# A change to a kernel

A Trainium2 kernel in raw Bass. Each change is traced through the code before it is run; then its result is given, and at the end why.

## The inputs

From the reference program:

~~~python
kernel_name = 'mk_flamingo_gated_d2_seqx_r8_ba0e2f'
~~~

The reference program's inputs, by name, type and shape:

~~~text
x: float32 [8, 56, 128]
ctx_1024: float32 [8, 1500, 128]
g_xattn: float32 [2]
g_ffn: float32 [2]
L0_ffn_w_q: float32 [128, 1024]
L0_ffn_keys: float32 [8, 32, 2, 64]
L0_ffn_w_down: float32 [8192, 128]
L0_ffn_w_up: float32 [8192, 128]
L1_xattn_Wq: float32 [128, 128]
L1_xattn_bq: float32 [128]
L1_xattn_Wk: float32 [128, 128]
L1_xattn_bk: float32 [128]
L1_xattn_Wv: float32 [128, 128]
L1_xattn_bv: float32 [128]
L1_xattn_Wo: float32 [128, 128]
L1_xattn_bo: float32 [128]
L1_ffn_W_router: float32 [128, 8]
L1_ffn_b_router: float32 [8]
L1_ffn_W1: float32 [8, 128, 512]
L1_ffn_b1: float32 [8, 512]
L1_ffn_W2: float32 [8, 512, 128]
L1_ffn_b2: float32 [8, 128]
~~~

## The kernel

This version passes the check below. Parts that the changes do not touch are left out, as marked.

~~~python
from contextlib import ExitStack
import concourse.bass as bass
from concourse import mybir
ALU = mybir.AluOpType
ACT = mybir.ActivationFunctionType
AX_X = mybir.AxisListType.X
F32 = mybir.dt.float32
BF16 = mybir.dt.bfloat16
F16 = mybir.dt.float16
I32 = mybir.dt.int32
U32 = mybir.dt.uint32
P = 128
BIG = 1.0e20
# ... lines 14 to 21 stand in the diff
    LB = P // NB
    C = 100
    NS = NI // C
    assert NS * C == NI and NS < LB and D == P
    BS = LB * (NJ + NS - 2)
    assert NI <= 2048
    STEPS = NJ + NS - 1
    PADJ = NS - 1
    JW = NJ + PADJ
    SLOT = C + 1
# ... lines 32 to 35 left out
    NPIECE = NI // PIECE
    SPP = PIECE // C
    PAIRS = NB // 2
    UN = NPIECE * PAIRS
    J64 = P // 2
    SQ_RING, D_RING = 3, 3
# ... lines 42 to 53 stand in the diff
    NCH = -(-NI // P)
    VT, VTW = NH // 2, 2 * DH + 1
    VW = VT * VTW
    UNITS = NH // 2 * NPIECE
    PRODUCTS = ((0, 0), (1, 0), (2, 0), (0, 2), (0, 1), (1, 1))
    NPR = len(PRODUCTS) * 2 * DH
    KPIECE = 375
    KPB = NI // KPIECE
    NKP = NB * KPB
# ... lines 63 to 69 left out
    NE, F = W1.shape[0], W1.shape[2]
    FC = F // P
    TT = TOK // 4
# ... lines 73 to 76 left out
    CODES = [(k * TB, TB) for k in range(NTB - 1)] + [(STEPS - TB, TB - 1), (STEPS - 1, 1)]
    NCODES = len(CODES)
    TILES = (range(3), range(3, 4))
    assert CUT % NJ == 0
    with ExitStack() as ctx:
        def sb(name, shape, dt=F32):
            return ctx.enter_context(nc.sbuf_tensor(name, shape, dt))
        def sem(name):
            return ctx.enter_context(nc.semaphore(name))
# ... lines 86 to 105 stand in the diff
        rise = [work[:, (4 + a) * N_B:(5 + a) * N_B] for a in range(2)]
        left = [work[:, 6 * N_B + a * N_B // 2:6 * N_B + (a + 1) * N_B // 2].bitcast(F16) for a in range(2)]
        rises = work[:, 7 * N_B:7 * N_B + N_B // 2].bitcast(F16)
# ... lines 109 to 113 left out
        def later(rows, n, dt=F32):
            nonlocal taken
            words = n if dt == F32 else -(-n // 2)
            ap = work[0:rows, taken:taken + words]
            taken += words
            assert taken <= 10 * N_B + TB * SLOT
            return ap if dt == F32 else ap.bitcast(dt)
# ... lines 121 to 125 left out
        xm2 = jump[:, o_xm:o_xm + NB * J64].rearrange("p (b j) -> p b j", b=NB)
        xn2 = jump[:, o_xm + NB * J64:o_xm + 2 * NB * J64].rearrange("p (b j) -> p b j", b=NB)
# ... lines 128 to 134 stand in the diff
        ones = sb("ones", [P, P])
# ... lines 136 to 154 left out
        Pm = R[0:C, 0:2 * NS * 2 * NJ].rearrange("c (r s n) -> c r s n", r=2, s=NS)
# ... lines 156 to 166 left out
        xnT = sb("xnT", [P, TOK])
        epsc = sb("epsc", [P, 1])
        pad0 = sb("pad0", [P, 1])
# ... lines 170 to 180 stand in the diff
        ixs = sb("ixs", [TT, 4, 2 * NHK])
        score = sb("score", [TT, 4, NHK])
# ... lines 183 to 204 stand in the diff
        nmx = sb("nmx", [2 * NJ, NH // 2])
        npart = sb("npart", [2 * NJ, NH // 2, 3], BF16)
        identb = later(P, P, BF16)
        Osb = arena[:, o_att + 6 * HQ:o_att + 6 * HQ + 4 * NJ].rearrange("p (a m q) -> p a m q", a=2, m=2)
        both = arena[:, o_att + 6 * HQ:o_att + 6 * HQ + 8 * NJ]
        assert o_att + 6 * HQ + 8 * NJ <= N_DIST + N_NAT + N_JUMP + N_R
# ... lines 211 to 217 stand in the diff
        nd = later(P, 4 * NJ).rearrange("p (a n) -> p a n", a=2)
        mk = sb("mk", [P, 2])
        mku = sb("mku", [P, 1])
        sel = later(P, P)
        mk2 = sb("mk2", [P, 1])
# ... lines 223 to 243 stand in the diff
        s_mw = sem("mean_weights_ready")
        s_xmz = sem("query_pads_zeroed")
        s_nat2 = [sem(f"nat_loaded{b}") for b in range(NB)]
# ... lines 247 to 260 left out
        s_turn = sem("distances_turned")
# ... lines 262 to 264 left out
        s_dt = sem("distances_by_lane")
        s_dtc = sem("distances_by_lane_copied")
        s_scan = sem("column_scanned")
        s_rise = sem("rises_ready")
# ... lines 269 to 272 left out
        s_hit = sem("hit_ready")
        s_hop = sem("hop_ready")
        s_z = sem("hops_placed")
        s_eb = sem("hops_spread")
        s_ebc = sem("hops_spread_copied")
        s_ex = sem("rows_summed")
# ... lines 279 to 282 left out
        s_out = sem("out_stored")
# ... lines 284 to 294 stand in the diff
        s_ql = sem("query_parts_laid")
        s_qpa = sem("query_parts_copied_by_act")
# ... lines 297 to 306 stand in the diff
        s_xnk = sem("tokens_transposed")
# ... lines 308 to 311 left out
        s_gath = [sem(f"rows_gathered{t}") for t in range(4)]
        s_hcol = sem("expert_dots_ready")
# ... lines 314 to 321 stand in the diff
        s_vc = sem("values_copied")
# ... lines 323 to 365 left out
        def _(sp):
# ... lines 367 to 375 stand in the diff
                sp.dma_start(key_parts[n // KPB, :, :, i:i + KPIECE].rearrange("x p i -> p x i"),
# ... lines 377 to 423 stand in the diff
            load_key_parts(2)
            for b in range(3, NB):
                sp.wait_ge(s_s2, NCH * (b - 2))
                load_key_parts(b)
            sp.wait_ge(s_s2, NCH * (NB - NB % 3))
            sp.dma_start(W1s, W1.rearrange("e d f -> d e f")).then_inc(s_w12, 16)
            sp.dma_start(W2s, W2.rearrange("e (c p) d -> p (e c) d", p=P)).then_inc(s_w12, 16)
            sp.wait_ge(s_fc, 1)
            sp.dma_start(out.rearrange("b j d -> (b j) d").rearrange("(t p) d -> p t d", t=4),
                         x_tok[:, :, :]).then_inc(s_out, 16)
            sp.wait_ge(s_out, 16)
        @block.gpsimd
        def _(pool):
# ... lines 437 to 445 left out
            done(nc.gpsimd.iota(twice[:, :], [[1, 2 * SLOT]], base=-int(OFF), channel_multiplier=0,
                                allow_small_or_imprecise_dtypes=True))
            done(nc.gpsimd.iota(rowc2[:, :], [[2 * SLOT, NS]], base=2 - int(OFF), channel_multiplier=2,
                                allow_small_or_imprecise_dtypes=True))
            pool.wait_ge(s_pool, n)
            done(nc.gpsimd.affine_select(out=ident[:, :], in_=ident[:, :], compare_op=ALU.not_equal, fill=1.0,
                                         base=0, pattern=[[-1, P]], channel_multiplier=1))
            done(nc.gpsimd.affine_select(out=first[:, :], in_=first[:, :], compare_op=ALU.not_equal, fill=1.0,
                                         base=0, pattern=[[-LB, NB]], channel_multiplier=1))
            bv_ = blk[:, :].rearrange("p (b s) -> p b s", s=LB)
            done(nc.gpsimd.affine_select(out=bv_, in_=bv_, compare_op=ALU.is_ge, fill=0.0,
                                         base=0, pattern=[[-LB, NB], [0, LB]], channel_multiplier=1))
            pool.wait_ge(s_pool, n)
# ... lines 459 to 466 stand in the diff
            done2(nc.gpsimd.tensor_scalar(mk[:, 0:1], l32[:, :], float(DH), None, ALU.is_lt))
            done2(nc.gpsimd.tensor_scalar(mk2[:, :], l32[:, :], float(2 * DH), None, ALU.is_lt))
# ... lines 469 to 492 stand in the diff
            done2(nc.gpsimd.affine_select(out=identb, in_=identb, compare_op=ALU.not_equal, fill=1.0, base=0,
                                          pattern=[[-1, P]], channel_multiplier=1))
            for t in range(4):
                pool.wait_ge(s_idx, t + 1)
                for h in range(NHK):
                    c = t * NHK + h
# ... lines 499 to 506 stand in the diff
            nc.gpsimd.memset(kp_words[2][NPR:P, :], 1.0 + 0x3F80 / 2.0 ** 23).then_inc(s_one, 1)
            pool.wait_ge(s_one, 2)
            nc.gpsimd.iota(eiota[:, :, :], [[0, 4], [1, NE]], base=-NE, channel_multiplier=0,
                           allow_small_or_imprecise_dtypes=True).then_inc(s_et, 1)
            nc.gpsimd.memset(sele, 0.0).then_inc(s_et, 1)
            for part in range(3):
# ... lines 513 to 519 stand in the diff
                steps += 1
                ins.then_inc(s_nst, 1)
                pool.wait_ge(s_nst, steps)
            half = lambda i: nd[:, i, :]
# ... lines 524 to 540 left out
        def _(act):
# ... lines 542 to 545 left out
            def squares(u):
# ... lines 547 to 549 left out
                nc.scalar.activation(sqT[:, u % SQ_RING, :, :], piece(ctxT, u), ACT.Square).then_inc(s_sq, 1)
            def dist_of(u):
                n, g = u // PAIRS, u % PAIRS
                act.wait_ge(s_turn, u + 1)
# ... lines 554 to 563 left out
            def lane_distances(q):
                act.wait_ge(s_dt, q + 1)
                if q >= 2:
                    act.wait_ge(s_scan, DT_STEPS * (q - 1))
                nc.scalar.activation(dts[:, (q % 2) * PIECE:(q % 2 + 1) * PIECE], ps[q % 2][:, 0:PIECE],
                                     ACT.Copy).then_inc(s_dtc, 1)
            def key_step(n):
                if n < NKP:
                    act.wait_ge(s_kp, n + 1)
                    if n >= KRING:
                        act.wait_ge(s_kd[n % KRING], 16 * (n // KRING))
                    nc.scalar.activation(kq[n % KRING][:, 0, :], ps[KBANKS[n % KRING]][:, 0:KPIECE], ACT.Identity,
                                         bias=cols[:, 1:2]).then_inc(s_kx[0], 1)
                for x in (1, 2):
                    m = n - x
                    if 0 <= m < NKP:
                        act.wait_ge(s_kr[x - 1], m + 1)
                        nc.scalar.activation(kq[m % KRING][:, x, :], ps[KBANKS[m % KRING]][:, 0:KPIECE], ACT.Identity,
                                             bias=cols[:, 1:2]).then_inc(s_kx[x], 1)
            def rise_signs(k):
                act.wait_ge(s_rise, k + 1)
                if k >= 1:
                    act.wait_ge(s_nv, min(k, NTB - 1))
                nc.scalar.activation(rises_of(k), rise[k % 2][:, 0:CODES[k][1] * C], ACT.Sign).then_inc(s_sgn, 1)
            for u in range(UN):
# ... lines 589 to 591 left out
                if u + SQ_RING < UN:
# ... lines 593 to 599 stand in the diff
                for i in KEY_STEPS[k]:
# ... lines 601 to 607 left out
            for n in range(NKP, NKP + 2):
                key_step(n)
# ... lines 610 to 615 stand in the diff
                    if i >= A_RING:
# ... lines 617 to 620 left out
            def path_sums(g):
                act.wait_ge(s_ex, g + 1)
                for par in range(2):
                    nc.scalar.activation(U[64 * par:64 * par + NJ, g, :], ps[SUM_BANK[g]][64 * par:64 * par + NJ, 0:D],
# ... lines 625 to 642 stand in the diff
                nc.scalar.activation(rstd[:, lo:hi], ps[LN_BANK[k]][:, lo:hi], ACT.Sqrt, bias=epsc[:, 0:1]
                                     ).then_inc(s_std, 1)
            for part, tiles in enumerate(TILES):
                deviation(1 + part)
                act.wait_ge(s_xnk, part + 1)
# ... lines 648 to 675 stand in the diff
                act.wait_ge(s_nmt, b + 1)
                nc.scalar.activation(QP[NPR:NPR + 3, :, b, :], maxrows[b % 2], ACT.Copy).then_inc(s_nmc, 1)
            def head_sums(b):
                act.wait_ge(s_pv, NCH * (b + 1))
# ... lines 680 to 687 left out
            def query_rows(half, m, bank):
                act.wait_ge(s_ql, half * NH // 2 + m + 1)
# ... lines 690 to 697 left out
            for b in range(NB):
                for c in range(NCH):
# ... lines 700 to 702 left out
                    rows = min(P, NI - c * P)
# ... lines 704 to 706 left out
                    nc.scalar.activation(
                        Pt[0:rows, g % 2, :].rearrange("p (a n) -> p a n", a=2),
                        banks[0:rows, 2 + 2 * (g % 2):4 + 2 * (g % 2), 0:HQ // 2], ACT.Exp,
                        scale=float(DH) ** -0.5).then_inc(s_exp, 1)
# ... lines 711 to 730 left out
            nc.scalar.activation(wT, ps[2].bitcast(BF16)[0:3 * NE, 0:TOK], ACT.Copy).then_inc(s_wtc, 1)
            for e in range(NE):
# ... lines 733 to 737 left out
                nc.scalar.activation(wBs[:, e % 2, :], ps[3 + e % 2][:, 0:TOK], ACT.Copy).then_inc(s_wbc, 1)
# ... lines 739 to 745 left out
        def _(ve):
# ... lines 747 to 795 left out
            for i, (lo, hi) in enumerate(PAIR_COLS):
                b0, b1 = lo // NJ, hi // NJ
# ... lines 798 to 815 left out
            def d2_of(u):
                ve.wait_ge(s_dot, u + 1)
                if u >= D_RING:
                    ve.wait_ge(s_turn, u - D_RING + 1)
# ... lines 820 to 824 left out
            def memory_layer():
# ... lines 826 to 848 left out
                add_alignment(0)
# ... lines 850 to 856 stand in the diff
                for t in range(1, 4):
# ... lines 858 to 867 left out
                def down(t):
                    ve.wait_ge(s_gath[t], 16 * NHK)
# ... lines 870 to 999 left out
            def expert_layer():
# ... lines 1001 to 1030 left out
                for e in range(NE):
                    ve.wait_ge(s_yu, FC * (e + 1))
                    ve.wait_ge(s_wbc, e + 1)
                    dst = xsq if e == 0 else xc
# ... lines 1035 to 1062 left out
            for t in range(STEPS):
# ... lines 1064 to 1080 left out
                if t == STEPS - 2:
                    rows_not_left(NTB - 2)
                    ve.wait_ge(s_scan, t + 1)
                    ve.wait_ge(s_code, NTB - 2)
# ... lines 1085 to 1087 left out
            ve.wait_ge(s_scan, STEPS)
# ... lines 1089 to 1095 left out
            ve.wait_ge(s_carry, NCODES)
            for t in range(STEPS - 1, 0, -1):
                if t < STEPS - 1:
                    ve.wait_ge(s_hop, STEPS - 1 - t)
                e = e_last[:, 0:1] if t == STEPS - 1 else ps[2][:, t:t + 1]
                nc.vector.scalar_tensor_tensor(
# ... lines 1102 to 1104 left out
                    op0=ALU.is_equal, op1=ALU.mult, accum_out=acc[:, t - 1:t]).then_inc(s_hit, 1)
            ve.wait_ge(s_hop, STEPS - 1)
# ... lines 1107 to 1111 left out
            ve.wait_ge(s_kd[KRING - 1], 16 * len(range(KRING - 1, NKP, KRING)))
            nc.vector.memset(U, 0.0)
            ve.wait_ge(s_eb, 1)
            for half in range(2):
                b0, b1 = half * NB // 2, (half + 1) * NB // 2
                nc.vector.tensor_copy(EB[:, b0:b1, :], ps[half][0:C, 0:NB // 2 * ZW].rearrange(
                    "c (b j) -> c b j", b=NB // 2)).then_inc(s_ebc, 1)
            ve.wait_ge(s_ebc, 2)
            for i in range(NB // 2 * NS):
                g, s = i // NS, i % NS
                if s == 0 and g >= 2:
                    ve.wait_ge(s_ex, g - 1)
# ... lines 1124 to 1134 left out
        def _(pe):
# ... lines 1136 to 1160 left out
            def turn(u):
# ... lines 1162 to 1167 left out
                last.then_inc(s_turn, 1)
# ... lines 1169 to 1183 left out
            def lane_columns(q):
                if q >= 2:
                    pe.wait_ge(s_dtc, q - 1)
                for i in range(DT_STEPS):
                    t = q * DT_STEPS + i
                    src = view(dist[:, :], [[JW - 1, P]], t + PADJ)
                    last = nc.tensor.transpose(ps[q % 2][:, i * C:(i + 1) * C], src, ident[0:C, 0:C])
                last.then_inc(s_dt, 1)
            def keys_of(n):
                if n >= KRING:
                    pe.wait_ge(s_kx[2], n - KRING + 1)
# ... lines 1195 to 1197 left out
            def take_off(n, x):
                pe.wait_ge(s_kx[x], n + 1)
# ... lines 1200 to 1220 left out
            for u in range(1, UN):
                dots(u)
                turn(u - 1)
                if u % PAIRS == 1 and u > 1:
# ... lines 1225 to 1231 stand in the diff
            keys_of(0)
            key_step(0)
            lane_columns(3)
            for k in range(2, NTB):
# ... lines 1236 to 1239 left out
                if k + 2 < NTB:
                    lane_columns(k + 2)
# ... lines 1242 to 1267 stand in the diff
                    pe.wait_ge(s_nat2[2 * g], 16)
                    pe.wait_ge(s_nat2[2 * g + 1], 16)
# ... lines 1270 to 1279 stand in the diff
            def sums_transposed(part):
# ... lines 1281 to 1284 left out
            def tokens(part):
# ... lines 1286 to 1289 left out
                for t in TILES[part]:
                    last = nc.tensor.transpose(ps[4 + part][0:TT, t * D:(t + 1) * D], xnT[:, t * TT:(t + 1) * TT],
                                               ident[:, :])
# ... lines 1293 to 1305 stand in the diff
            mean_of(1)
# ... lines 1307 to 1310 left out
            pe.wait_ge(s_fold_sb, 1)
# ... lines 1312 to 1331 stand in the diff
                    last = nc.tensor.transpose(ps[(1, 6)[part]][:, t * TT:(t + 1) * TT], x_tok[:, t, :],
                                               ident[0:TT, 0:TT])
# ... lines 1334 to 1337 left out
            for part in range(2):
                lo, hi = LN_COLS[3 + part]
                pe.wait_ge(s_xn, 3 + part)
                nc.tensor.matmul(ps[2][:, lo:hi], Wq_sb, xnT[:, lo:hi], start=True, stop=True).then_inc(s_q, 1)
# ... lines 1342 to 1349 left out
            for m in range(NH // 2):
                query_rows(0, m, m)
# ... lines 1352 to 1358 stand in the diff
                for half in range(2):
                    last = nc.tensor.matmul(ps[1][:, lo:hi], WoAB[:, half, :], OAB[:, half, lo:hi],
                                            start=(half == 0), stop=(half == 1))
                last.then_inc(s_wo, 1)
# ... lines 1363 to 1369 stand in the diff
                if k >= ring:
# ... lines 1371 to 1383 left out
            def weigh_values(g):
                b, c = g // NCH, g % NCH
                rows = min(P, NI - c * P)
# ... lines 1387 to 1400 left out
            for m in range(NH // 2):
                if m >= 6:
                    pe.wait_ge(s_qpa, NH // 4 + m - 5)
                query_rows(1, m, m % 6)
            maxima_to_rows(0)
            pe.wait_ge(s_qpa, NH // 4 + NH // 2)
            for b in range(NB):
                pe.wait_ge(s_nmc, b + 1)
                for c in range(NCH):
                    g = b * NCH + c
                    rows = min(P, NI - c * P)
# ... lines 1412 to 1491 left out
            for t in range(4):
# ... lines 1493 to 1502 stand in the diff
    from concourse.bass_utils import run_bass_kernel_spmd
    nc = bacc.Bacc("TRN2", target_bir_lowering=False, num_devices=1)
    laid = dict(inputs)
    ctx = np.asarray(inputs["ctx_1024"])
# ... lines 1507 to 1512 stand in the diff
        a = np.ascontiguousarray(laid[name])
        arrays[f"in_{name}"] = a
        args.append(nc.dram_tensor(f"in_{name}", a.shape, mybir.dt.from_np(a.dtype), kind="ExternalInput").ap())
    shape = np.asarray(inputs["x"]).shape
# ... lines 1517 to 1520 left out
~~~

## The check

Each version is built for the chip and then run in the instruction-level simulator with its race detector on. The run must end, and the outputs must be finite and agree with the reference within bounds. A version can fail by a data race, a semaphore race, a deadlock, NaN or inf, wrong values, a read of memory that it has not written, or a refusal by the build. The simulator fills memory that was never written with NaN and refuses most reads of bytes that still belong to an earlier tile.

## Change 1, to the kernel above

~~~diff
--- before.py
+++ after.py
@@ -14,8 +14,7 @@
 EPS = 1.0e-5
 def view(ap, dims, offset=0):
     return bass.AP(tensor=ap.tensor, offset=ap.offset + offset, ap=[list(ap.ap[0])] + dims)
-def build_gated_layers(nc, x_T, ctx_T, ctx_nat, g_xattn, g_ffn, w_q, keys, w_tab, Wq, bq, Wk, bk, Wv, bv, Wo, bo,
-                       W_router, b_router, W1, b1, W2, b2, out):
+def build_gated_layers(nc, x_T, ctx_T, ctx_nat, g_xattn, g_ffn, weights, fold_w, w_tab, W1, W2, out):
     NB, NJ, D = out.shape
     NI = ctx_T.shape[1] // NB
     TOK = NB * NJ
@@ -42,12 +41,11 @@
     TB = 5
     NTB = STEPS // TB
     assert NTB * TB == STEPS
-    RING = 4
     KRING = 4
-    HOPS_A_LOAD = 10
+    FIRST_VALUE_HOP = 6
     DT_STEPS = PIECE // C
-    NHK, NK = keys.shape[0], keys.shape[1]
-    FOLD = w_q.shape[1]
+    NHK, NK = 8, 32
+    FOLD = fold_w.shape[1] // 3 * 2
     NH = 16
     DH = D // NH
     HQ = NH * NJ
@@ -86,20 +84,28 @@
         banks = ctx.enter_context(nc.psum_tensor("banks", [P, 8, 512], F32))
         ps = [banks[:, i, :] for i in range(8)]
         ctxT = sb("ctxT", [P, NB * NI])
-        N_DIST, N_NAT, N_JUMP, N_R = NB * BS + P, RING * NS * D, NJ * C, (STEPS + 1) * SLOT
+        N_DIST, N_NAT, N_JUMP, N_R = NB * BS + P, 4 * NS * D, NJ * C, (STEPS + 1) * SLOT
         arena = sb("arena", [P, N_DIST + N_NAT + N_JUMP + N_R])
         o_nat, o_jump, o_R = N_DIST, N_DIST + N_NAT, N_DIST + N_NAT + N_JUMP
         dist = arena[0:C, 0:N_DIST]
-        nat = arena[0:C, o_nat:o_jump].rearrange("c (r s d) -> c r s d", r=RING, s=NS)
         jump = arena[:, o_jump:o_R]
         work = sb("work", [P, 10 * TB * C + TB * SLOT])
         N_B = TB * C
-        where = arena[:, o_jump:o_jump + STEPS * SLOT // 2].bitcast(F16)
-        o_kq = o_jump + STEPS * SLOT // 2
+        NVALS = NCH * NB * VW + 32
+        where = arena[:, NVALS:NVALS + STEPS * SLOT // 2].bitcast(F16)
+        assert N_DIST <= NVALS and NVALS + STEPS * SLOT // 2 <= o_jump
+        o_kq = o_jump
         KQW = -(-3 * KPIECE // 2)
         kq_words = [arena[:, o_kq + r * KQW:o_kq + (r + 1) * KQW] for r in range(KRING - 1)] + [work[:, 8 * N_B:8 * N_B + KQW]]
         kq = [w.bitcast(BF16)[:, 0:3 * KPIECE].rearrange("p (x i) -> p x i", x=3) for w in kq_words]
-        assert o_kq + (KRING - 1) * KQW <= o_R and 8 * N_B + KQW <= 10 * N_B
+        NW = NS * D
+        o_n1 = o_kq + (KRING - 1) * KQW
+        o_n0 = o_R + 2 * NS * 2 * NJ
+        o_fold = o_R + N_R - FOLD - FOLD // 2
+        assert o_n1 + 2 * NW <= o_R and o_n0 + NW <= o_fold
+        nat = [arena[0:C, o:o + NW] for o in (o_n0, o_n1, o_n1 + NW)] + \
+            [ctxT[0:C, i * NW:(i + 1) * NW] for i in range(NB - 3)]
+        assert 8 * N_B + KQW <= 10 * N_B
         R = arena[:, o_R:]
         mring = work[:, 0:2 * N_B]
         dts = work[:, 2 * N_B:4 * N_B]
@@ -128,7 +134,17 @@
         assert o_xm + 2 * NB * J64 <= N_JUMP
         bbc = sb("bbc", [P, PAIRS])
         ident = sb("ident", [P, P])
-        Wk_sb = sb("Wk_sb", [P, D])
+        wts = sb("wts", [P, weights.shape[1]])
+        at = 0
+        def weight(n):
+            nonlocal at
+            at += n
+            return wts[:, at - n:at]
+        Wk_sb, cols = weight(D), weight(3)
+        Wq_sb, Wv_sb = weight(D), weight(D)
+        WoAB = weight(2 * D).rearrange("p (a d) -> p a d", a=2)
+        bvAB, Wr, b1s, b2s, brB = weight(2), weight(W1.shape[0]), weight(NE * F // P), weight(NE), weight(NE)[0:TT, :]
+        assert at == weights.shape[1]
         key_parts = nc.dram_tensor("key_parts", (NB, 3, P, NI), BF16, kind="Internal").ap()
         G = 2 * DH
         meanw = sb("meanw", [P, P])
@@ -170,11 +186,8 @@
         warm = sb("warm", [P, 1])
         left_last = sb("left_last", [P, C], F16)
         SUM_BANK = (6, 7, 5, 4)
-        o_fold = N_R - 3 * FOLD
-        wq_sb = R[:, o_fold:o_fold + FOLD]
-        keyn = R[0:2 * NK, o_fold + FOLD:o_fold + 2 * FOLD].rearrange("k (c f) -> k c f", f=P)
-        wqT = R[:, o_fold + 2 * FOLD:o_fold + 3 * FOLD]
-        keyT = sb("keyT", [P, FOLD // 2])
+        foldw = arena[:, o_fold:o_fold + FOLD + FOLD // 2]
+        wqT, keyT = foldw[:, 0:FOLD], foldw[:, FOLD:]
         fold = sb("fold", [P, FOLD // 2])
         kiota = later(TT, 2 * NHK * NK)
         mxs = sb("mxs", [TT, 4, 2 * NHK])
@@ -183,22 +196,19 @@
         idxf = sb("idxf", [TT, 4, NHK])
         idx = sb("idx", [TT, 4 * NHK], U32)
         hcol = sb("hcol", [TT, 4, NHK])
-        gath = arena[0:TT, 0:4 * NHK * 2 * D].rearrange("p (t h d) -> p t h d", t=4, h=NHK)
+        o_att = NVALS
+        o_kp = o_att + 6 * HQ + 8 * NJ + NH // 2 * 3 * NPR // 2
+        gath = arena[0:TT, o_kp:o_kp + 4 * NHK * 2 * D].rearrange("p (t h d) -> p t h d", t=4, h=NHK)
         prod = later(P, NHK * D)
-        vals = arena[:, o_nat:o_nat + NCH * NB * VW + 32]
-        o_att = o_nat + NCH * NB * VW + 32
+        vals = arena[:, 0:NVALS]
         Pt = arena[:, o_att:o_att + 2 * HQ].rearrange("p (r n) -> p r n", r=2)
         KPW = NH // 2 * NI // 2
-        kp_words = [ctxT[:, 0:KPW], ctxT[:, KPW:2 * KPW], arena[:, 0:KPW]]
+        kp_words = [ctxT[:, 0:KPW], ctxT[:, KPW:2 * KPW], arena[:, o_kp:o_kp + KPW]]
         KP = [w.bitcast(BF16).rearrange("p (m i) -> p m i", m=NH // 2) for w in kp_words]
-        assert KPW <= N_DIST
+        assert o_kp + 4 * NHK * 2 * D <= o_R + N_R and KPW <= 4 * NHK * 2 * D
         QP = arena[:, o_att + 2 * HQ:o_att + 6 * HQ].bitcast(BF16).rearrange(
             "p (m b n) -> p m b n", m=NH // 2, b=NB)
         Qm = Pt.rearrange("p r n -> p (r n)")[:, 0:2 * TOK]
-        Wq_sb, Wv_sb = later(P, D), later(P, D)
-        WoAB = later(P, 2 * D).rearrange("p (a d) -> p a d", a=2)
-        bvAB = sb("bvAB", [P, 2])
-        cols = sb("cols", [P, 3])
         hm = sb("hm", [P, 2])
         QS = later(P, 3 * 2 * TOK, BF16).rearrange("p (x n) -> p x n", x=3)
         mx3 = sb("mx3", [2 * NJ, 2, NH // 2, NPIECE])
@@ -211,7 +221,7 @@
         o_pick = o_att + 6 * HQ + 8 * NJ
         picks = arena[:, o_pick:o_pick + NH // 2 * 3 * NPR // 2].bitcast(BF16).rearrange(
             "p (m x n) -> p m x n", m=NH // 2, x=3)
-        assert o_pick + NH // 2 * 3 * NPR // 2 <= N_DIST + N_NAT + N_JUMP + N_R
+        assert o_pick + NH // 2 * 3 * NPR // 2 == o_kp
         masked = later(P, 8 * NJ)
         num = masked[:, 0:4 * NJ].rearrange("p (i a q) -> p i a q", i=2, a=2)
         OAB = QS.rearrange("p x n -> p (x n)").bitcast(F32)[:, 0:2 * TOK].rearrange("p (a n) -> p a n", a=2)
@@ -223,21 +233,17 @@
         l32 = sb("l32", [P, 1])
         maxrows = [ps[6 + r].bitcast(BF16)[NPR:NPR + 3, 0:HQ].rearrange("p (m n) -> p m n", m=NH // 2)
                    for r in range(2)]
-        W1s = arena[:, 0:NE * F].rearrange("p (e f) -> p e f", e=NE)
-        W2s = arena[:, NE * F:2 * NE * F].rearrange("p (u d) -> p u d", d=D)
-        assert 2 * NE * F <= N_DIST
-        Wr = sb("Wr", [P, NE])
-        brB = sb("brB", [TT, NE])
-        b1s = sb("b1s", [P, NE * F // P])
-        b2s = sb("b2s", [P, NE])
+        W1s = arena[:, o_kp:o_kp + NE * F].rearrange("p (e f) -> p e f", e=NE)
+        W2s = arena[:, o_kp + NE * F:o_kp + 2 * NE * F].rearrange("p (u d) -> p u d", d=D)
+        assert o_kp + 2 * NE * F <= o_R + N_R
         eiota = sb("eiota", [TT, 4, NE])
         lg = later(TT, 6 * 4 * NE).rearrange("p (i n) -> p i n", i=6)
         rs = sb("rs", [TT, 8, 4])
         wparts = sb("wparts", [TT, 4, 3 * NE], BF16)
         wT = later(3 * NE, TOK, BF16)
         sele = prod[0:3 * NE, :].bitcast(BF16)[:, 0:NE * P].rearrange("p (e n) -> p e n", n=P)
-        hT = arena[:, o_nat:o_nat + 4 * TOK].rearrange("p (r n) -> p r n", r=4)
-        wBs = arena[:, o_nat + 4 * TOK:o_nat + 6 * TOK].rearrange("p (r n) -> p r n", r=2)
+        hT = arena[:, 0:4 * TOK].rearrange("p (r n) -> p r n", r=4)
+        wBs = arena[:, 4 * TOK:6 * TOK].rearrange("p (r n) -> p r n", r=2)
         s_x = sem("x_loaded")
         s_small = sem("small_loaded")
         s_ctx = [sem(f"context_piece_loaded{u}") for u in range(UN)]
@@ -284,11 +290,10 @@
         s_tabs = sem("attention_tables_step")
         s_lane32 = sem("row_of_quarter_ready")
         s_et = sem("expert_tables_step")
-        s_wk = sem("key_weights_loaded")
         s_kx = [sem(f"key_part_rounded{x}") for x in range(3)]
         s_kr = [sem(f"key_part_taken_off{x}") for x in range(2)]
         s_kd = [sem(f"key_parts_stored{r}") for r in range(KRING)]
-        s_kpl = [sem(f"key_parts_loaded{r}") for r in range(3)]
+        s_kpl = [[sem(f"key_parts_loaded{r}_{half}") for half in range(2)] for r in range(3)]
         s_am = sem("path_starts_ready")
         s_pm = sem("path_masks_ready")
         s_qs = sem("queries_split")
@@ -297,10 +302,8 @@
         s_qpv = sem("query_parts_copied_by_dve")
         s_picks = sem("row_picks_ready")
         s_one = sem("ones_rows_ready")
-        s_keyz = sem("key_tiles_zeroed")
-        s_keys = sem("keys_loaded")
-        s_foldT = sem("fold_inputs_transposed")
-        s_foldc = sem("fold_inputs_copied")
+        s_wqT = sem("memory_query_weights_loaded")
+        s_vz = sem("value_tiles_filled")
         s_fold = sem("keys_folded")
         s_fold_sb = sem("folded_keys_copied")
         s_xr = sem("hidden_state_updated")
@@ -314,8 +317,7 @@
         s_gelu = sem("expert_gelu_ready")
         s_otok = sem("memory_output_ready")
         s_oT = sem("memory_output_transposed")
-        s_wz = sem("weight_tiles_zeroed")
-        s_w = sem("attention_weights_loaded")
+        s_w = sem("weights_loaded")
         s_w12 = sem("expert_weights_loaded")
         s_tab = sem("attention_tables_ready")
         s_vp = sem("values_projected")
@@ -367,9 +369,7 @@
             sp.dma_start(xT[:, :], x_T[:, :]).then_inc(s_x, 16)
             for u in range(UN):
                 sp.dma_start(piece(ctxT, u), piece(ctx_T, u)).then_inc(s_ctx[u], 16)
-            sp.dma_start(Wk_sb[:, :], Wk[:, :]).then_inc(s_wk, 16)
-            for i, src in enumerate((bq, bk, bo)):
-                sp.dma_start(cols[:, i:i + 1], src.rearrange("(d a) -> d a", a=1)).then_inc(s_wk, 16)
+            sp.dma_start(wts[:, :], weights[:, :]).then_inc(s_w, 16)
             def store_keys(n):
                 sp.wait_ge(s_kx[2], n + 1)
                 i = n % KPB * KPIECE
@@ -377,47 +377,26 @@
                              kq[n % KRING]).then_inc(s_kd[n % KRING], 16)
             for n in range(NKP):
                 store_keys(n)
-                if n % 5 == 2 and n // 5 < RING:
-                    b = n // 5
-                    sp.dma_start(nat[:, b, :, :], ctx_nat[:, b, :, :]).then_inc(s_nat2[b], 16)
-            sp.wait_ge(s_dt, NTB * TB // DT_STEPS)
-            for b in range(RING, NB):
-                sp.wait_ge(s_hop, HOPS_A_LOAD * (b - RING) + 1)
-                o = (b - RING) * NS * D
-                sp.dma_start(dist[:, o:o + NS * D].rearrange("c (s d) -> c s d", d=D),
-                             ctx_nat[:, b, :, :]).then_inc(s_nat2[b], 16)
-            sp.wait_ge(s_keyz, 1)
-            sp.dma_start(wq_sb[:, :], w_q[:, :]).then_inc(s_keys, 16)
-            kv = keys.rearrange("(m a) k p f -> a p k m f", a=2)
-            for a in range(2):
-                for p in range(2):
-                    sp.dma_start(keyn[NK * a:NK * (a + 1), 4 * p:4 * p + 4, 64 * a:64 * a + 64], kv[a, p]
-                                 ).then_inc(s_keys, 16)
-            sp.wait_ge(s_wz, 1)
-            for dst, src in ((Wq_sb, Wq), (Wv_sb, Wv)):
-                sp.dma_start(dst, src[:, :]).then_inc(s_w, 16)
-            r = G
-            for g in range(VT):
-                q, half = 32 * (g % 4), g // 4
-                sp.dma_start(WoAB[q:q + r, half, :], Wo[G * g:G * g + r, :]).then_inc(s_w, 16)
-                sp.dma_start(bvAB[q:q + r, half:half + 1], bv[G * g:G * g + r].rearrange("(d a) -> d a", a=1)
-                             ).then_inc(s_w, 16)
-            sp.dma_start(Wr[:, :], W_router[:, :]).then_inc(s_w, 16)
-            sp.dma_start(brB[:, :], bass.AP(tensor=b_router.tensor, offset=0, ap=[[0, TT], [1, NE]])
-                         ).then_inc(s_w, 16)
-            sp.dma_start(b2s[:, :], b2.rearrange("e d -> d e"), allow_slow_non_contiguous=True).then_inc(s_w, 16)
-            sp.dma_start(b1s[:, :], b1.rearrange("e (c p) -> p (e c)", p=P), allow_slow_non_contiguous=True
-                         ).then_inc(s_w, 16)
+                if n in (4, 10):
+                    b = 1 + n // 10
+                    sp.wait_ge(s_turn, UN)
+                    sp.dma_start(nat[b], ctx_nat[:, b, :, :].rearrange("c s d -> c (s d)")).then_inc(s_nat2[b], 16)
+            sp.wait_ge(s_rise, NCODES)
+            sp.dma_start(foldw, fold_w[:, :]).then_inc(s_wqT, 16)
+            for b in (0, *range(3, NB)):
+                if b >= 3:
+                    sp.wait_ge(s_vp, NCH // 4 * -(-(b - 2) * NW // NI))
+                sp.dma_start(nat[b], ctx_nat[:, b, :, :].rearrange("c s d -> c (s d)")).then_inc(s_nat2[b], 16)
             def load_key_parts(b):
                 for c, (kx, _) in enumerate(PRODUCTS):
+                    if b < 2 and c >= 2:
+                        sp.wait_ge(s_kpl[b][c % 2], 16 * (c // 2))
                     sp.dma_start(KP[b % 3][c:NPR:len(PRODUCTS), :, :],
                                  key_parts[b, kx].rearrange("(m r) i -> r m i", r=2 * DH)
-                                 ).then_inc(s_kpl[b % 3], 16)
+                                 ).then_inc(s_kpl[b % 3][c % 2], 16)
             for r in range(KRING):
                 sp.wait_ge(s_kd[r], 16 * len(range(r, NKP, KRING)))
-            sp.wait_ge(s_vc, NCH // 4 * NB)
-            for t in range(4):
-                sp.wait_ge(s_gath[t], 16 * NHK)
+            sp.wait_ge(s_ex, NB // 2)
             for b in range(2):
                 load_key_parts(b)
             sp.wait_ge(s_otok, 4)
@@ -459,8 +438,6 @@
             nc.gpsimd.affine_select(out=bv_, in_=bv_, compare_op=ALU.is_ge, fill=0.0,
                                     base=LB - 1, pattern=[[LB, NB], [0, LB]], channel_multiplier=-1
                                     ).then_inc(s_const, 1)
-            pool.wait_ge(s_rise, NCODES)
-            nc.gpsimd.memset(keyn, 0.0).then_inc(s_keyz, 1)
             s_t = s_tabs
             done2 = lambda ins: ins.then_inc(s_t, 1)
             pool.wait_ge(s_lane32, 1)
@@ -469,24 +446,22 @@
             pool.wait_ge(s_t, 2)
             done2(nc.gpsimd.tensor_tensor(mk[:, 1:2], mk2[:, :], mk[:, 0:1], ALU.subtract))
             done2(nc.gpsimd.tensor_scalar(mku[:, :], mk2[:, :], -1.0, 1.0, ALU.mult, ALU.add))
-            done2(nc.gpsimd.memset(bvAB[:, :], 0.0))
+            pool.wait_ge(s_dt, NTB)
+            vt = vals[:, 0:NCH * NB * VW].rearrange("p (c g w) -> p c g w", g=VT, w=VTW)
+            nc.gpsimd.memset(vt[:, :, :, 2 * DH], 1.0).then_inc(s_vz, 1)
+            nc.gpsimd.memset(vals[:, NCH * NB * VW:], 0.0).then_inc(s_vz, 1)
+            nc.gpsimd.memset(vt[:, NCH - 1::NCH, 0, 0:32 - VTW], 0.0).then_inc(s_vz, 1)
             pool.wait_ge(s_uT, 2)
             for r in range(KRING):
                 pool.wait_ge(s_kd[r], 16 * len(range(r, NKP, KRING)))
-            nc.gpsimd.iota(kiota, [[0, 2 * NHK], [1, NK]], base=-NK, channel_multiplier=0,
-                           allow_small_or_imprecise_dtypes=True)
+            done2(nc.gpsimd.iota(kiota, [[0, 2 * NHK], [1, NK]], base=-NK, channel_multiplier=0,
+                                 allow_small_or_imprecise_dtypes=True))
             pool.wait_ge(s_t, 5)
-            nc.gpsimd.memset(WoAB, 0.0).then_inc(s_wz, 1)
-            vt = vals[:, 0:NCH * NB * VW].rearrange("p (c g w) -> p c g w", g=VT, w=VTW)
-            done2(nc.gpsimd.memset(vt[:, :, :, 2 * DH], 1.0))
-            done2(nc.gpsimd.memset(vals[:, NCH * NB * VW:], 0.0))
-            done2(nc.gpsimd.memset(vt[:, NCH - 1::NCH, 0, 0:32 - VTW], 0.0))
-            pool.wait_ge(s_t, 8)
             done2(nc.gpsimd.memset(QP[NPR:P, :, :, :], 0.0))
-            pool.wait_ge(s_t, 9)
+            pool.wait_ge(s_t, 6)
             done2(nc.gpsimd.memset(sel, 0.0))
             done2(nc.gpsimd.memset(identb, 0.0))
-            pool.wait_ge(s_t, 11)
+            pool.wait_ge(s_t, 8)
             selv = sel.rearrange("p (t m) -> p t m", m=32)
             done2(nc.gpsimd.affine_select(out=selv, in_=selv, compare_op=ALU.not_equal, fill=1.0, base=-2 * DH,
                                           pattern=[[-32, 4], [0, 32]], channel_multiplier=1))
@@ -499,8 +474,8 @@
                     nc.gpsimd.indirect_dma_start(
                         out=gath[:, t, h, :], out_offset=None, in_=w_tab[:, :],
                         in_offset=bass.IndirectOffsetOnAxis(ap=idx[:, c:c + 1], axis=0)).then_inc(s_gath[t], 16)
-            pool.wait_ge(s_t, 13)
-            pool.wait_ge(s_vc, NCH // 4 * NB)
+            pool.wait_ge(s_t, 10)
+            pool.wait_ge(s_ex, NB // 2)
             nc.gpsimd.memset(ctxT[NPR:P, 0:2 * KPW], 1.0 + 0x3F80 / 2.0 ** 23).then_inc(s_one, 1)
             pool.wait_ge(s_otok, 4)
             pool.wait_ge(s_one, 1)
@@ -513,7 +488,7 @@
                 pool.wait_ge(s_et, 2 + part)
                 nc.gpsimd.affine_select(out=sele, in_=sele, compare_op=ALU.not_equal, fill=1.0, base=-part * NE,
                                         pattern=[[-1, NE], [0, P]], channel_multiplier=1).then_inc(s_et, 1)
-            pool.wait_ge(s_t, 13)
+            pool.wait_ge(s_t, 10)
             steps = 0
             def step(ins):
                 nonlocal steps
@@ -593,7 +568,7 @@
                     squares(u + SQ_RING)
             lane_distances(2)
             rise_signs(0)
-            act.wait_ge(s_wk, 16 * 4)
+            act.wait_ge(s_w, 16)
             key_step(0)
             lane_distances(3)
             for k in range(2, NTB):
@@ -610,6 +585,19 @@
             act.wait_ge(s_small, 32)
             nc.scalar.activation(gt[:, :], g4[:, :], ACT.Tanh).then_inc(s_gate, 1)
             nc.scalar.activation(warm[:, :], epsc[:, :], ACT.Sqrt)
+            act.wait_ge(s_vz, 3)
+            for n in range(NCH // 4 * NB):
+                b, i = n // (NCH // 4), n % (NCH // 4)
+                act.wait_ge(s_vp, n + 1)
+                tail = NI - (NCH - 1) * P if i == NCH // 4 - 1 else P
+                for r, c0, c1 in ((P, 0, 4),) if tail == P else ((P, 0, 3), (tail, 3, 4)):
+                    dst = vals[0:r, (b * NCH + 4 * i + c0) * VW:(b * NCH + 4 * i + c1) * VW].rearrange(
+                        "p (c g w) -> p c g w", g=VT, w=VTW)
+                    last = nc.scalar.activation(
+                        dst[:, :, :, 0:2 * DH],
+                        ps[4 + n % 4][0:r, c0 * D:c1 * D].rearrange("p (c g w) -> p c g w", g=VT, w=2 * DH),
+                        ACT.Copy)
+                last.then_inc(s_vc, 1)
             def path_starts(g):
                 for s in range(NS):
                     i = g * NS + s
@@ -625,18 +613,12 @@
                                          ACT.Copy).then_inc(s_u, 1)
             act.wait_ge(s_ebc, 2)
             path_starts(0)
-            act.wait_ge(s_foldT, 1)
-            nc.scalar.activation(wqT[:, 0:FOLD // 2], ps[1], ACT.Copy)
-            nc.scalar.activation(wqT[:, FOLD // 2:], ps[2], ACT.Copy)
-            nc.scalar.activation(keyT[:, :], ps[7], ACT.Copy).then_inc(s_foldc, 1)
+            act.wait_ge(s_fold, 1)
+            nc.scalar.activation(fold[:, :], ps[3], ACT.Copy).then_inc(s_fold_sb, 1)
             for g in range(1, NB // 2):
                 path_starts(g)
-            path_sums(0)
-            path_sums(1)
-            act.wait_ge(s_fold, 1)
-            nc.scalar.activation(fold[:, :], ps[1], ACT.Copy).then_inc(s_fold_sb, 1)
-            path_sums(2)
-            path_sums(3)
+            for g in range(NB // 2):
+                path_sums(g)
             def deviation(k):
                 lo, hi = LN_COLS[k]
                 act.wait_ge(s_var, k + 2)
@@ -648,28 +630,11 @@
                 t0, t1 = tiles[0], tiles[-1] + 1
                 nc.scalar.activation(x_tok[:, t0:t1, :], ps[4 + part][0:TT, t0 * D:t1 * D].rearrange(
                     "p (t d) -> p t d", d=D), ACT.Copy).then_inc(s_xnc, 1)
-            act.wait_ge(s_tabs, 13)
-            GELU_AT = (8, 15)
             def gelu(t):
                 act.wait_ge(s_hcol, t + 1)
                 nc.scalar.activation(hcol[:, t, :], hcol[:, t, :], ACT.Gelu).then_inc(s_gelu, 1)
-            for b in range(NB):
-                for i in range(NCH // 4):
-                    n = b * (NCH // 4) + i
-                    act.wait_ge(s_vp, n + 1)
-                    tail = NI - (NCH - 1) * P if i == NCH // 4 - 1 else P
-                    for r, c0, c1 in ((P, 0, 4),) if tail == P else ((P, 0, 3), (tail, 3, 4)):
-                        dst = vals[0:r, (b * NCH + 4 * i + c0) * VW:(b * NCH + 4 * i + c1) * VW].rearrange(
-                            "p (c g w) -> p c g w", g=VT, w=VTW)
-                        last = nc.scalar.activation(
-                            dst[:, :, :, 0:2 * DH],
-                            ps[4 + n % 2][0:r, c0 * D:c1 * D].rearrange("p (c g w) -> p c g w", g=VT, w=2 * DH),
-                            ACT.Copy)
-                    last.then_inc(s_vc, 1)
-                    if n in GELU_AT:
-                        gelu(GELU_AT.index(n))
-            gelu(2)
-            gelu(3)
+            for t in range(4):
+                gelu(t)
             deviation(3)
             deviation(4)
             def maxima_rows(b):
@@ -850,7 +815,7 @@
                 centre(1)
                 add_alignment(1)
                 scale(1)
-                ve.wait_ge(s_wz, 1)
+                ve.wait_ge(s_tabs, 5)
                 choose(0)
                 centre(2)
                 scale(2)
@@ -1225,7 +1190,7 @@
                     pe.wait_ge(s_dist, u - 1)
                     lane_columns(u // PAIRS - 1)
             turn(UN - 1)
-            pe.wait_ge(s_wk, 16 * 4)
+            pe.wait_ge(s_w, 16)
             pe.wait_ge(s_blk, 1)
             pe.wait_ge(s_dist, UN)
             lane_columns(2)
@@ -1242,26 +1207,41 @@
             for k in range(NTB - 2, NCODES):
                 jump_codes(k)
             key_step(NKP)
-            for t in range(STEPS - 1, 0, -1):
-                pe.wait_ge(s_hit, STEPS - t)
+            def value(i):
+                n, k = i // 4, i % 4
+                b, c = i // NCH, i % NCH
+                if k == 0 and n >= 4:
+                    pe.wait_ge(s_vc, n - 3)
+                rows = min(P, NI - c * P)
+                last = nc.tensor.matmul(ps[4 + n % 4][0:rows, k * D:(k + 1) * D],
+                                        ctxT[:, b * NI + c * P:b * NI + c * P + rows], Wv_sb, start=True, stop=True)
+                if k == 3:
+                    last.then_inc(s_vp, 1)
+            values = 0
+            for h in range(STEPS - 1):
+                t = STEPS - 1 - h
+                pe.wait_ge(s_hit, h + 1)
                 nc.tensor.matmul(ps[2][:, t - 1:t], blk16[:, :], acc[:, t - 1:t], start=True, stop=True
                                  ).then_inc(s_hop, 1)
+                if h == FIRST_VALUE_HOP:
+                    pe.wait_ge(s_kx[2], NKP)
+                due = max(0, h - FIRST_VALUE_HOP + 1) * NB * NCH // (STEPS - 1 - FIRST_VALUE_HOP)
+                for i in range(values, due):
+                    value(i)
+                values = due
+            assert values == NB * NCH
             pe.wait_ge(s_z, 1)
             for half in range(2):
                 last = nc.tensor.matmul(ps[half][0:C, 0:NB // 2 * ZW], ones[:, 0:C],
                                         zt[:, half * NB // 2:(half + 1) * NB // 2, :].rearrange("p b j -> p (b j)"),
                                         start=True, stop=True)
             last.then_inc(s_eb, 1)
-            pe.wait_ge(s_keys, 16 * 5)
-            pe.wait_ge(s_kx[2], NKP)
-            pe.wait_ge(s_ebc, 2)
+            pe.wait_ge(s_wqT, 16)
             for c in range(8):
-                nc.tensor.transpose(ps[1 + c // 4][:, (c % 4) * P:(c % 4 + 1) * P], wq_sb[:, c * P:(c + 1) * P],
-                                    ident[:, :])
-            for c in range(8):
-                last = nc.tensor.transpose(ps[7][:, c * 2 * NK:(c + 1) * 2 * NK], keyn[:, c, :],
-                                           ident[0:2 * NK, 0:2 * NK])
-            last.then_inc(s_foldT, 1)
+                last = nc.tensor.matmul(ps[3][:, c * 2 * NK:(c + 1) * 2 * NK], wqT[:, c * P:(c + 1) * P],
+                                        keyT[:, c * 2 * NK:(c + 1) * 2 * NK], start=True, stop=True)
+            last.then_inc(s_fold, 1)
+            pe.wait_ge(s_vc, NCH // 4 * NB)
             def sums(g, slabs):
                 if slabs[0] == 0:
                     pe.wait_ge(s_pm, NS * (g + 1))
@@ -1270,10 +1250,9 @@
                 for s in slabs:
                     for par in range(2):
                         b = 2 * g + par
-                        rows = nat[:, b, s, :] if b < RING else \
-                            dist[:, ((b - RING) * NS + s) * D:((b - RING) * NS + s + 1) * D]
                         last = nc.tensor.matmul(ps[SUM_BANK[g]][64 * par:64 * par + NJ, 0:D],
-                                                Pm[:, g % 2, s, par * NJ:(par + 1) * NJ], rows,
+                                                Pm[:, g % 2, s, par * NJ:(par + 1) * NJ],
+                                                nat[b][:, s * D:(s + 1) * D],
                                                 start=(s == 0), stop=(s == NS - 1), skip_group_check=True)
                 if slabs[-1] == NS - 1:
                     last.then_inc(s_ex, 1)
@@ -1293,13 +1272,9 @@
                 last.then_inc(s_xnk, 1)
             sums(0, range(NS))
             sums(1, range(NS))
-            pe.wait_ge(s_foldc, 1)
-            for c in range(8):
-                last = nc.tensor.matmul(ps[1][:, c * 2 * NK:(c + 1) * 2 * NK], wqT[:, c * P:(c + 1) * P],
-                                        keyT[:, c * 2 * NK:(c + 1) * 2 * NK], start=True, stop=True)
-            last.then_inc(s_fold, 1)
             sums(2, range(NS))
             sums(3, range(NS // 2))
+            pe.wait_ge(s_fold_sb, 1)
             sums_transposed(0)
             sums(3, range(NS // 2, NS))
             pe.wait_ge(s_xr, 1)
@@ -1312,20 +1287,7 @@
             tokens(0)
             variance_of(2)
             tokens(1)
-            pe.wait_ge(s_w, 16 * 22)
             pe.wait_ge(s_xnc, 2)
-            for b in range(NB):
-                for i in range(NCH // 4):
-                    n = b * (NCH // 4) + i
-                    if n >= 2:
-                        pe.wait_ge(s_vc, n - 1)
-                    for k in range(4):
-                        c = 4 * i + k
-                        rows = min(P, NI - c * P)
-                        last = nc.tensor.matmul(ps[4 + n % 2][0:rows, k * D:(k + 1) * D],
-                                                ctxT[:, b * NI + c * P:b * NI + c * P + rows], Wv_sb,
-                                                start=True, stop=True)
-                    last.then_inc(s_vp, 1)
             for part, tiles in enumerate(TILES):
                 pe.wait_ge(s_otok, tiles[-1] + 1)
                 for t in tiles:
@@ -1352,7 +1314,7 @@
             pe.wait_ge(s_qpa, NH // 4)
             pe.wait_ge(s_qpv, NH // 4)
             pe.wait_ge(s_one, 1)
-            pe.wait_ge(s_tabs, 13)
+            pe.wait_ge(s_tabs, 10)
             def project_output(part):
                 lo, hi = LN_COLS[5 + part]
                 pe.wait_ge(s_ob, hi // NJ)
@@ -1363,7 +1325,8 @@
             def row_scores(b, u):
                 k = b * UNITS + u
                 if u == 0:
-                    pe.wait_ge(s_kpl[b % 3], 16 * len(PRODUCTS) * (b // 3 + 1))
+                    for half in range(2):
+                        pe.wait_ge(s_kpl[b % 3][half], 16 * len(PRODUCTS) // 2 * (b // 3 + 1))
                     if b == 2:
                         pe.wait_ge(s_one, 2)
                 ring = 6 if b == 0 else 2
@@ -1493,10 +1456,26 @@
                 last = nc.tensor.transpose(ps[1][0:TT, t * D:(t + 1) * D], xT[:, t * TT:(t + 1) * TT],
                                            ident[:, :])
             last.then_inc(s_fT, 1)
-_INS = ["x_T", "ctx_T", "ctx_nat", "g_xattn", "g_ffn", "L0_ffn_w_q", "L0_ffn_keys", "w_tab",
-        "L1_xattn_Wq", "L1_xattn_bq", "L1_xattn_Wk", "L1_xattn_bk", "L1_xattn_Wv", "L1_xattn_bv",
-        "L1_xattn_Wo", "L1_xattn_bo", "L1_ffn_W_router", "L1_ffn_b_router", "L1_ffn_W1", "L1_ffn_b1",
-        "L1_ffn_W2", "L1_ffn_b2"]
+_INS = ["x_T", "ctx_T", "ctx_nat", "g_xattn", "g_ffn", "weights", "fold_w", "w_tab", "L1_ffn_W1", "L1_ffn_W2"]
+def laid_weights(inputs, np):
+    v = lambda name: np.asarray(inputs["L1_" + name], np.float32)
+    WoAB, bvAB = np.zeros((P, 2, P), np.float32), np.zeros((P, 2), np.float32)
+    Wo, bv = v("xattn_Wo").reshape(2, 4, 16, P), v("xattn_bv").reshape(2, 4, 16)
+    for half in range(2):
+        for q in range(4):
+            WoAB[32 * q:32 * q + 16, half], bvAB[32 * q:32 * q + 16, half] = Wo[half, q], bv[half, q]
+    NE = v("ffn_b2").shape[0]
+    return np.concatenate([
+        v("xattn_Wk"), np.stack([v("xattn_bq"), v("xattn_bk"), v("xattn_bo")], axis=1), v("xattn_Wq"), v("xattn_Wv"),
+        WoAB.reshape(P, -1), bvAB, v("ffn_W_router"), v("ffn_b1").reshape(NE, -1, P).transpose(2, 0, 1).reshape(P, -1),
+        v("ffn_b2").T, np.tile(v("ffn_b_router"), (P, 1))], axis=1)
+def laid_fold(inputs, np):
+    keys = np.asarray(inputs["L0_ffn_keys"], np.float32)
+    kt = np.zeros((2, 64, 2, 4, 2, 32), np.float32)
+    for a in range(2):
+        kt[a, :, :, :, a, :] = keys.reshape(4, 2, 32, 2, 64)[:, a].transpose(3, 2, 0, 1)
+    wq = np.asarray(inputs["L0_ffn_w_q"]).reshape(P, -1, P).transpose(2, 1, 0)
+    return np.concatenate([wq.reshape(P, -1), kt.reshape(P, -1)], axis=1)
 def kernel(**inputs):
     import numpy as np
     from concourse import bacc
@@ -1507,6 +1486,8 @@
     laid["x_T"] = np.asarray(inputs["x"]).reshape(-1, P).T
     laid["ctx_T"] = ctx.reshape(-1, P).T
     laid["ctx_nat"] = ctx.reshape(ctx.shape[0], -1, 100, P).transpose(2, 0, 1, 3)
+    laid["weights"] = laid_weights(inputs, np)
+    laid["fold_w"] = laid_fold(inputs, np)
     laid["w_tab"] = np.concatenate([np.asarray(inputs["L0_ffn_w_down"]), np.asarray(inputs["L0_ffn_w_up"])], axis=1)
     arrays, args = {}, []
     for name in _INS:
~~~

### Trace

1. The hunks, in order.
 - Signature and constants: packed `weights` and `fold_w`; `FIRST_VALUE_HOP = 6`; `NHK, NK = 8, 32`.
 - Arena: `where`, `kq`, `nat`, `foldw`, `vals`, `gath`, KP ring 2, `W1s`/`W2s`, `hT`, `wBs` move. `nat[3..]` goes into `ctxT`.
 - `wts` replaces ten weight tiles; `later` loses Wq, Wv and WoAB.
 - Semaphores: `s_wqT`, `s_vz` and a split `s_kpl` are new; six are removed.
 - SP: one weight load, new waits for `nat`, KP loads after `s_ex`.
 - Pool: value fills after `s_dt`; `s_tabs` counted to 10 instead of 13.
 - ACT: value copies before `path_starts`; fold copy from `ps[3]`.
 - PE: value matmuls inside the hops on banks 4–7; fold into `ps[3]`.
 - Host: `laid_weights`, `laid_fold`.

2. Sizes. KPIECE 375, C 100 and `GELU_AT` up to 15 fit NI=1500, NB=8: NS=15, NCH=12, LB=16. The asserts bound NJ. `NVALS` = 12·8·136+32 = 13088. `NVALS + STEPS*SLOT//2 <= o_jump` needs 13088+50.5·S ≤ 128·S+7680, so S ≥ 70. S is a multiple of 5 and NJ ≤ 64, so NJ is 56 or 61. For 56, S=70: N_DIST 8960, o_jump 16640, `where` ends 16623, which fits. o_R=22240 and N_R=7171. `o_n1` = 16640+3·563 = 18329, +3840 = 22169 ≤ 22240. `o_n0` = 22240+3360 = 25600, +1920 = 27520 ≤ o_fold = 27875. `o_kp` = 13088+5376+448+1152 = 20064, +8192 = 28256 ≤ 29411. The asserts hold; 61 is looser.

3. SBUF total: `wts` is 5·128+5+3·NE+NE·F/128 columns. It replaces Wk_sb (128), keyT (512), cols, bvAB, Wr, brB, b1s and b2s, so growth is nearly nil.

4. Host layout. Old `keyn[32a+k, 4p+m, 64a+f]` transposed is keyT[64a+f, (4p+m)·64+32a+k]; `kt[a, f, p, m, a, k]` is the same. `wq.transpose(2,1,0)` gives [f, c, d], as the PE transposes gave. Wo rows 16·(4·half+q) land at partition 32q. The concatenation order matches the `weight(...)` calls, so `at == weights.shape[1]`. FOLD = 1536//3·2 = 1024.

5. Are `where` and `vals` disjoint in the hops? `vals` ends at 13088, where `where` begins. ACT writes below, DVE reads above.

6. Is `dist` dead when Pool fills `vals`? Pool waits `s_dt, NTB`; `lane_columns` runs for q=0..NTB-1, one increment each. That is all the PE reads of `dist`.

7. Jump area: `kq` at o_jump may cover the early rings. ACT writes it after `s_kp`, which PE raises after `turn(UN - 1)`; MATMULs complete in program order (the Trainium skill's TensorE page). `nat[1]` and `nat[2]` load behind `s_turn, UN`. n=4 gives b=1, n=10 gives b=2. The full list of ring definitions is left out.

8. R area: `nat[0]` and `foldw` load behind `s_rise, NCODES`, the condition the old key memset used. The last old 1024 words were written only after `s_foldT`; whether anything reads the final slots after the last rise stands in left-out DVE lines.

9. `ctxT` reuse. For b=3 columns 0..1920 span batches 0 and 1; the wait is 3·ceil(1920/1500)=6, the groups of those two. For b=7: 3·7=21 covers columns to 9600 of 10500. Key matmuls precede the values on PE. KP loads and the ones memset wait `s_ex, 4`, after all sums and values.

10. Value loop. h=6 gives due = 96//63 = 1; h=7 gives 3; h=68 gives 63·96//63 = 96, so the assert holds. At n=4 PE waits `s_vc` 1, which frees bank 4; at n=23 it waits 20. Banks 4–7 may be key banks; `s_kx[2], NKP` shows ACT has read the last one. The last group copies 92 rows of column block 3, exactly what is written.

11. Banks after the values: sums use 6, 7, 5, 4 after `s_vc, 24`. Fold uses `ps[3]`, whose earlier consumers are in left-out lines; all codes are consumed through `s_carry` before the hits. The removed `s_ebc` wait protected `ps[1]`; nothing writes it until sums are transposed, after masks that DVE builds from EB.

12. Deadlock question. PE hop → `s_vc` → ACT → `s_vz` 3 → Pool → `s_dt` and `s_lane32`. `s_dt` completes before the hops. `s_lane32` is raised in left-out code; if that came after the hops a cycle would form. Its operand is only a row number, which suggests setup code, but no printed line settles it. SP waits on `s_vp` from b=3 on, after every key store, so it feeds nothing the hops need.

13. ACT order: `path_starts(3)` needs masks of g=2 and 3, which need `s_ex` 1 and 2. PE gives those from `sums(0)` and `sums(1)` without any path sum being copied. `s_fold` precedes the sums. No cycle.

14. `s_tabs`: 4 table ops, kiota 5, QP 6, two memsets 8, two selects 10. DVE waits 5 for `kiota`; PE waits 10. ACT writes QP rows 96..98 after `s_nmt`, which follows PE's wait for 10.

15. Gathers: `gath` 20064..28256 overlaps `nat[0..2]`, Pm and part of `foldw`. Pool first waits `s_uT, 2` and then `s_idx`, which follow every sum and the fold. QP overlaps `kq` and `nat[1]`; Pool waits all `s_kd` and `s_uT, 2`. `W1s` and KP ring 2 wait `s_s2` and `s_otok`.

16. KP loads: c=2 waits `s_kpl[b][0]` 16 with only c=0 issued on it; c=4 waits 32. Each half totals 48, PE's value; for b=3 it is 96. At no waited value can two transfers mix.

17. Weights: one transfer, 16. PE and ACT wait on it before the keys; later users follow through PE. Wv_sb is loaded before the first value. The `s_wqT` wait precedes the fold.

18. Weighing: no printed line shows a fault. The riskiest access is `nat[3..]` landing in `ctxT`, closed by `sp.wait_ge(s_vp, NCH // 4 * -(-(b - 2) * NW // NI))`. The residual risks are the unseen `s_lane32` producer and late R readers. The forecast is a pass.

Verdict before the run: it passes the check (chance of passing: 74 in 100).

### Result

The version passed the check. It also gave the right result on a Trainium2 chip.

## Why change 1 passed

A near version failed with a semaphore race:

~~~text
SemaphoreRace: SP (I-155) waits for semaphore $173 key_parts_loaded0 >= 16, which can be met by SP (I-152) (incremented it to 16) and also by SP (I-153) (incremented it to 32): on hardware the wait may pass after either.
~~~

From that version to this one:

~~~diff
--- before.py
+++ after.py
@@ -294,5 +294,5 @@
         s_kr = [sem(f"key_part_taken_off{x}") for x in range(2)]
         s_kd = [sem(f"key_parts_stored{r}") for r in range(KRING)]
-        s_kpl = [sem(f"key_parts_loaded{r}") for r in range(3)]
+        s_kpl = [[sem(f"key_parts_loaded{r}_{half}") for half in range(2)] for r in range(3)]
         s_am = sem("path_starts_ready")
         s_pm = sem("path_masks_ready")
@@ -391,8 +391,8 @@
                 for c, (kx, _) in enumerate(PRODUCTS):
                     if b < 2 and c >= 2:
-                        sp.wait_ge(s_kpl[b], 16 * (c - 1))
+                        sp.wait_ge(s_kpl[b][c % 2], 16 * (c // 2))
                     sp.dma_start(KP[b % 3][c:NPR:len(PRODUCTS), :, :],
                                  key_parts[b, kx].rearrange("(m r) i -> r m i", r=2 * DH)
-                                 ).then_inc(s_kpl[b % 3], 16)
+                                 ).then_inc(s_kpl[b % 3][c % 2], 16)
             for r in range(KRING):
                 sp.wait_ge(s_kd[r], 16 * len(range(r, NKP, KRING)))
@@ -1326,5 +1326,6 @@
                 k = b * UNITS + u
                 if u == 0:
-                    pe.wait_ge(s_kpl[b % 3], 16 * len(PRODUCTS) * (b // 3 + 1))
+                    for half in range(2):
+                        pe.wait_ge(s_kpl[b % 3][half], 16 * len(PRODUCTS) // 2 * (b // 3 + 1))
                     if b == 2:
                         pe.wait_ge(s_one, 2)
~~~

The delicate place is the paced loading of key parts for `b < 2`, where SP waits on completion counts of its own transfers. `sp.wait_ge(s_kpl[b][c % 2], 16 * (c // 2))` keeps it right. At c=2 it waits for 16 on half 0, where only c=0 has been issued. At c=3 it waits for 16 on half 1, where only c=1 has. At c=4 and c=5 it waits for 32, and each half's second transfer was issued only after its first had completed. PE then needs 16·6//2·1 = 48 on each half, the full sum of three transfers, and 96 for b=3 to 5.

The near version kept one semaphore per ring slot and waited for `16 * (c - 1)`, so at c=2 it waited for 16 with c=0 and c=1 both in flight. The message reports this: $173 `key_parts_loaded0 >= 16` can be met by I-152 or by I-153, likely c=0 and c=1.

The rule is in the message and in the Trainium skill's DMA page: engines finish independently, so two transfers sharing a semaphore can fill an intermediate count between them. In the near version that wait only paced the issue, and PE still waited for all 96, so wrong data on a chip is not shown; not run.

The trace in hindsight. The forecast was right. Step 16 decided it, giving 16 and 32 for the SP waits, 48 for PE and 96 for b=3. Its words "At no waited value can two transfers mix" rest for b=2 and above on PE's wait for the combined full sum, since no SP wait separates the three transfers on each half, and, between two rounds on one slot, on `sp.wait_ge(s_s2, NCH * (b - 2))`, which puts the next round's transfers after PE's earlier wait. Steps 7, 8, 11 and 12 rested partly on left-out lines. The pass settles the cycle doubted in step 12 over `s_lane32`, since the run ended, and the late R readers of step 8 for the checker.

To carry over. When DMAs are paced by waits on their own completions, check for each intermediate wait value which transfers on that semaphore can be in flight; each transfer that the wait does not count must be ordered after the wait or after the completions that it counts, or the wait must be for the full sum of all issued.
